# Covariance stage reorganised: sample slots packed in pairs, z layout, covariance matmuls, and the fold of the two halves

A Trainium2 kernel in raw Bass, reviewed for correctness before it was run.

## The reference

~~~python
import numpy as np
import jax
import jax.numpy as jnp
def _softmax(x, axis=-1):
    return jax.nn.softmax(x, axis=axis)
def _gelu(x):
    return jax.nn.gelu(x, approximate=True)
def _silu(x):
    return jax.nn.silu(x)
def _sigmoid(x):
    return jax.nn.sigmoid(x)
def _layernorm(x, axis=-1, eps=1e-5):
    m = jnp.mean(x, axis=axis, keepdims=True)
    v = jnp.var(x, axis=axis, keepdims=True)
    return (x - m) / jnp.sqrt(v + eps)
def _scatter_add(tgt, idx, src, axis=0):
    return tgt.at[idx].add(src)
def _segment_sum(src, seg, n):
    return jax.ops.segment_sum(src, seg, n)
kernel_name = 'mk_conv_seq_d2_conv_nhwc256_95fdbd'
def setup_inputs(seed: int = 0):
    np.random.seed(seed)
    _w = jnp.asarray
    def _rec_inputs():
        import jax
        import jax.numpy as jnp
        _gk = jax.random.key(seed)
        x = -0.0003929 + 0.9999 * jax.random.normal(jax.random.fold_in(_gk, 1), (4, 64, 256, 256), jnp.float32)
        return x
    x = _rec_inputs()
    def _L0_conv_setup():
        import jax, jax.numpy as jnp
        import numpy as np
        import math
        B, D_MODEL, EMB, ORDER, SEQ = (4, 64, 33, 64, 256)
        TARGET, FAST_PCT, SLOW_PCT = (0.01, 0.3, 1.5)
        def _pos_emb(L, emb_dim):
            t = jnp.linspace(0.0, 1.0, L)[None, :, None]
            bands = (emb_dim - 1) // 2
            t_r = jnp.linspace(0.0, L - 1.0, L)[None, :, None]
            w = 2.0 * math.pi * t_r / L
            f = jnp.linspace(0.0001, bands - 1.0, bands)[None, None]
            zc = jnp.exp(-1j * f * w)
            z = jnp.concatenate([t, zc.real, zc.imag], axis=-1)
            return (z.astype(jnp.float32), t.astype(jnp.float32))
        def _implicit_filter(z, w1, b1, w2, b2, w3, b3, wo, freq, t, deltas):
            h = jnp.sin(freq * (z @ w1 + b1))
            h = jnp.sin(freq * (h @ w2 + b2))
            h = jnp.sin(freq * (h @ w3 + b3))
            h = h @ wo
            decay = jnp.exp(-t * jnp.abs(deltas))
            return h * decay
        key = jax.random.key(seed)
        ks = jax.random.split(key, 24)
        z, _ = _pos_emb(SEQ, EMB)
        def lin(k, fan_in, fan_out):
            return jax.random.normal(k, (fan_in, fan_out), jnp.float32) / np.sqrt(fan_in)
        inp = {'x': jax.random.normal(ks[0], (B, D_MODEL, SEQ, SEQ), jnp.float32), 'z': z, 'Xw1': lin(ks[1], EMB, ORDER), 'Xb1': jax.random.normal(ks[2], (ORDER,), jnp.float32) * 0.02, 'Xw2': lin(ks[3], ORDER, ORDER), 'Xb2': jax.random.normal(ks[4], (ORDER,), jnp.float32) * 0.02, 'Xw3': lin(ks[5], ORDER, ORDER), 'Xb3': jax.random.normal(ks[6], (ORDER,), jnp.float32) * 0.02, 'Xwo': lin(ks[7], ORDER, D_MODEL), 'Xfreq': jnp.ones((1, ORDER), jnp.float32), 'Yw1': lin(ks[8], EMB, ORDER), 'Yb1': jax.random.normal(ks[9], (ORDER,), jnp.float32) * 0.02, 'Yw2': lin(ks[10], ORDER, ORDER), 'Yb2': jax.random.normal(ks[11], (ORDER,), jnp.float32) * 0.02, 'Yw3': lin(ks[12], ORDER, ORDER), 'Yb3': jax.random.normal(ks[13], (ORDER,), jnp.float32) * 0.02, 'Ywo': lin(ks[14], ORDER, D_MODEL), 'Yfreq': jnp.ones((1, ORDER), jnp.float32), 'bias': jax.random.normal(ks[15], (D_MODEL,), jnp.float32), 'L': SEQ}
        return inp
    _L0_conv_all = _L0_conv_setup()
    _L0_conv_in = {k: v for k, v in _L0_conv_all.items() if k in ('z', 'Xw1', 'Xb1', 'Xw2', 'Xb2', 'Xw3', 'Xb3', 'Xwo', 'Xfreq', 'Yw1', 'Yb1', 'Yw2', 'Yb2', 'Yw3', 'Yb3', 'Ywo', 'Yfreq', 'bias', )}
    del _L0_conv_all
    def _L1_conv_setup():
        import jax, jax.numpy as jnp
        import numpy as np
        BLOCK = 64
        EPS = 0.01
        N_ITER = 5
        STRIDE = 3
        def _isqrt_newton_schulz(A, num_iters):
            dim = A.shape[0]
            normA = jnp.linalg.norm(A)
            Y = A / normA
            I = jnp.eye(dim, dtype=A.dtype)
            Z = jnp.eye(dim, dtype=A.dtype)
            for _ in range(num_iters):
                T = 0.5 * (3.0 * I - Z @ Y)
                Y = Y @ T
                Z = T @ Z
            return Z / jnp.sqrt(normA)
        key = jax.random.key(seed)
        x = jax.random.normal(key, (32, 64, 256, 256), dtype=jnp.float32)
        return {'x': x}
    _L1_conv_all = _L1_conv_setup()
    _L1_conv_in = {k: v for k, v in _L1_conv_all.items() if k in ()}
    del _L1_conv_all
    return {
        "x": x,
        "L0_conv_z": _L0_conv_in["z"],
        "L0_conv_Xw1": _L0_conv_in["Xw1"],
        "L0_conv_Xb1": _L0_conv_in["Xb1"],
        "L0_conv_Xw2": _L0_conv_in["Xw2"],
        "L0_conv_Xb2": _L0_conv_in["Xb2"],
        "L0_conv_Xw3": _L0_conv_in["Xw3"],
        "L0_conv_Xb3": _L0_conv_in["Xb3"],
        "L0_conv_Xwo": _L0_conv_in["Xwo"],
        "L0_conv_Xfreq": _L0_conv_in["Xfreq"],
        "L0_conv_Yw1": _L0_conv_in["Yw1"],
        "L0_conv_Yb1": _L0_conv_in["Yb1"],
        "L0_conv_Yw2": _L0_conv_in["Yw2"],
        "L0_conv_Yb2": _L0_conv_in["Yb2"],
        "L0_conv_Yw3": _L0_conv_in["Yw3"],
        "L0_conv_Yb3": _L0_conv_in["Yb3"],
        "L0_conv_Ywo": _L0_conv_in["Ywo"],
        "L0_conv_Yfreq": _L0_conv_in["Yfreq"],
        "L0_conv_bias": _L0_conv_in["bias"],
    }
def reference(x, L0_conv_z, L0_conv_Xw1, L0_conv_Xb1, L0_conv_Xw2, L0_conv_Xb2, L0_conv_Xw3, L0_conv_Xb3, L0_conv_Xwo, L0_conv_Xfreq, L0_conv_Yw1, L0_conv_Yb1, L0_conv_Yw2, L0_conv_Yb2, L0_conv_Yw3, L0_conv_Yb3, L0_conv_Ywo, L0_conv_Yfreq, L0_conv_bias):
    import jax
    import jax.numpy as jnp
    def _L0_conv_ref(x, z, Xw1, Xb1, Xw2, Xb2, Xw3, Xb3, Xwo, Xfreq, Yw1, Yb1, Yw2, Yb2, Yw3, Yb3, Ywo, Yfreq, bias, L):
        import jax, jax.numpy as jnp
        import numpy as np
        import math
        B, D_MODEL, EMB, ORDER, SEQ = (4, 64, 33, 64, 256)
        TARGET, FAST_PCT, SLOW_PCT = (0.01, 0.3, 1.5)
        def _pos_emb(L, emb_dim):
            t = jnp.linspace(0.0, 1.0, L)[None, :, None]
            bands = (emb_dim - 1) // 2
            t_r = jnp.linspace(0.0, L - 1.0, L)[None, :, None]
            w = 2.0 * math.pi * t_r / L
            f = jnp.linspace(0.0001, bands - 1.0, bands)[None, None]
            zc = jnp.exp(-1j * f * w)
            z = jnp.concatenate([t, zc.real, zc.imag], axis=-1)
            return (z.astype(jnp.float32), t.astype(jnp.float32))
        def _implicit_filter(z, w1, b1, w2, b2, w3, b3, wo, freq, t, deltas):
            h = jnp.sin(freq * (z @ w1 + b1))
            h = jnp.sin(freq * (h @ w2 + b2))
            h = jnp.sin(freq * (h @ w3 + b3))
            h = h @ wo
            decay = jnp.exp(-t * jnp.abs(deltas))
            return h * decay
        d_model = x.shape[1]
        t = jnp.linspace(0.0, 1.0, L)[None, :, None].astype(jnp.float32)
        max_dec = math.log(TARGET) / FAST_PCT
        min_dec = math.log(TARGET) / SLOW_PCT
        deltas = jnp.linspace(min_dec, max_dec, d_model)[None, None].astype(jnp.float32)
        hx = _implicit_filter(z, Xw1, Xb1, Xw2, Xb2, Xw3, Xb3, Xwo, Xfreq, t, deltas)
        hy = _implicit_filter(z, Yw1, Yb1, Yw2, Yb2, Yw3, Yb3, Ywo, Yfreq, t, deltas)
        k = jnp.einsum('ijk,imk->ijmk', hx, hy)[0]
        k = jnp.transpose(k, (2, 0, 1))
        fft_size = 2 * L
        k_f = jnp.fft.rfft2(k, s=(fft_size, fft_size)) / fft_size
        u_f = jnp.fft.rfft2(x.astype(jnp.float32), s=(fft_size, fft_size))
        y = jnp.fft.irfft2(u_f * k_f, s=(fft_size, fft_size))[..., :L, :L]
        out = y + x * bias[:, None, None]
        return out.astype(x.dtype)
    def _L1_conv_ref(x):
        import jax, jax.numpy as jnp
        import numpy as np
        BLOCK = 64
        EPS = 0.01
        N_ITER = 5
        STRIDE = 3
        def _isqrt_newton_schulz(A, num_iters):
            dim = A.shape[0]
            normA = jnp.linalg.norm(A)
            Y = A / normA
            I = jnp.eye(dim, dtype=A.dtype)
            Z = jnp.eye(dim, dtype=A.dtype)
            for _ in range(num_iters):
                T = 0.5 * (3.0 * I - Z @ Y)
                Y = Y @ T
                Z = T @ Z
            return Z / jnp.sqrt(normA)
        N, C, H, W = x.shape
        B = BLOCK
        x1 = jnp.transpose(x, (1, 0, 2, 3)).reshape(B, -1)
        x1_s = x1[:, ::STRIDE ** 2]
        mean1 = jnp.mean(x1_s, axis=-1, keepdims=True)
        xc = x1 - mean1
        cov = x1_s @ x1_s.T / x1_s.shape[1] + EPS * jnp.eye(B, dtype=x.dtype)
        deconv = _isqrt_newton_schulz(cov, N_ITER)
        out = deconv @ xc
        out = jnp.transpose(out.reshape(C, N, H, W), (1, 0, 2, 3))
        return out
    def _gn(v, G=32, eps=1e-5):
        B_, H_, W_, C_ = v.shape
        g = v.reshape(B_, H_, W_, G, C_ // G)
        m = jnp.mean(g, axis=(1, 2, 4), keepdims=True)
        s = jnp.var(g, axis=(1, 2, 4), keepdims=True)
        return ((g - m) / jnp.sqrt(s + eps)).reshape(v.shape)
    def _ln_c(v, eps=1e-6):
        m = jnp.mean(v, axis=-1, keepdims=True)
        s = jnp.var(v, axis=-1, keepdims=True)
        return (v - m) / jnp.sqrt(s + eps)
    def _ln_t(v, eps=1e-5):
        m = jnp.mean(v, axis=-1, keepdims=True)
        s = jnp.var(v, axis=-1, keepdims=True)
        return (v - m) / jnp.sqrt(s + eps)
    def _to_tokens(v):
        B_, H_, W_, C_ = v.shape
        return v.reshape(B_, H_ * W_, C_)
    def _from_tokens(t, like):
        return t.reshape(like.shape)
    x = _L0_conv_ref(x, L0_conv_z, L0_conv_Xw1, L0_conv_Xb1, L0_conv_Xw2, L0_conv_Xb2, L0_conv_Xw3, L0_conv_Xb3, L0_conv_Xwo, L0_conv_Xfreq, L0_conv_Yw1, L0_conv_Yb1, L0_conv_Yw2, L0_conv_Yb2, L0_conv_Yw3, L0_conv_Yb3, L0_conv_Ywo, L0_conv_Yfreq, L0_conv_bias, 256)
    x = _L1_conv_ref(x)
    return x
_drawn_inputs = setup_inputs
def setup_inputs(seed=0):
    import zlib
    import numpy as np
    out = dict(_drawn_inputs(seed))
    spreads = {'L0_conv_Xfreq': (1.0, 0.6), 'L0_conv_Yfreq': (1.0, 0.6)}
    factors = {'L0_conv_z': 3.814,
     'L0_conv_Xw1': 3.858,
     'L0_conv_Xb1': 8.0,
     'L0_conv_Xw2': 3.776,
     'L0_conv_Xb2': 8.0,
     'L0_conv_Xw3': 3.671,
     'L0_conv_Xb3': 8.0,
     'L0_conv_Xwo': 3.584,
     'L0_conv_Yw1': 3.619,
     'L0_conv_Yb1': 8.0,
     'L0_conv_Yw2': 3.422,
     'L0_conv_Yb2': 8.0,
     'L0_conv_Yw3': 3.61,
     'L0_conv_Yb3': 8.0,
     'L0_conv_Ywo': 3.562}
    for name, (base, spread) in spreads.items():
        noise = np.random.default_rng([zlib.crc32(name.encode()), seed]).standard_normal(out[name].shape)
        drawn = base * np.exp(spread * noise) if base else spread * noise
        out[name] = jnp.asarray(drawn.astype(out[name].dtype))
    for name, factor in factors.items():
        out[name] = (out[name] * factor).astype(out[name].dtype)
    return out
~~~

## The kernel before

This version passed the check below.

~~~python
import math
from contextlib import ExitStack
import concourse.bass as bass
from concourse import mybir
F32 = mybir.dt.float32
F32R = mybir.dt.float32r
I32 = mybir.dt.int32
ALU = mybir.AluOpType
ACT = mybir.ActivationFunctionType
AX_X = mybir.AxisListType.X
P = 128
B, C, S = 4, 64, 256
EMB, ORDER = 33, 64
HB = S // P
IMG = HB * S
STRIDE = 9
GROUPS = -(-S // STRIDE)
N_SAMPLES = -(-(B * S * S) // STRIDE)
EPS = 0.01
N_ITER = 5
PAIRS = B // 2
GLEN = S + P
MAGIC = 1.5 * 2.0 ** 23
TWO_PI = 2 * math.pi
PI_HI = 6.28125
PI_MID = math.floor((TWO_PI - PI_HI) * 2.0 ** 21) / 2.0 ** 21
PI_LO = TWO_PI - PI_HI - PI_MID
PI_BELOW = 3.1415925
MIN_DEC = -math.log(0.01) / 1.5
MAX_DEC = -math.log(0.01) / 0.3
UNROLL = 4
X_SLOTS = 4
TROWS = 4
TILES = PAIRS * (P // TROWS)
T_SLOTS = 16
O_SLOTS = 4
UNITS = 2
def conv_whiten(nc, x, first, hidden, columns, bias, out):
    g_dram = nc.dram_tensor("filters", [2 * C, GLEN], F32, kind="Internal").ap()
    y_dram = nc.dram_tensor("convolved", [C, P, B * IMG], F32, kind="Internal").ap()
    with ExitStack() as ctx:
        def sb(name, shape, dt=F32):
            return ctx.enter_context(nc.sbuf_tensor(name, shape, dt))
        def sem(name):
            return ctx.enter_context(nc.semaphore(name))
        XW, YW, PW = B * IMG, B * IMG, B * HB * GROUPS * STRIDE
        z_cols = (C + 1) * B * HB * GROUPS
        arena_cols = X_SLOTS * XW + 2 * YW + 2 * PW + z_cols
        arena = sb("arena", [P, arena_cols])
        at = 0
        x_sb = [arena[:, at + k * XW:at + (k + 1) * XW] for k in range(X_SLOTS)]
        at += X_SLOTS * XW
        y_sb = [arena[:, at + k * YW:at + (k + 1) * YW] for k in range(2)]
        at += 2 * YW
        masked = [arena[:, at + k * PW:at + (k + 1) * PW].rearrange("p (i w) -> p i w", i=B * HB)
                  for k in range(2)]
        at += 2 * PW
        z_sb = arena[:, at:at + z_cols].rearrange("p (c s) -> p c s", c=C + 1)
        mask_scratch = [arena[:, at + k * YW:at + (k + 1) * YW] for k in range(3)]
        TW = TROWS * IMG
        t_in = [arena[:, k * TW:(k + 1) * TW] for k in range(at // TW)]
        filter_space, block_space, mask = (sb(n, [P, TW]) for n in ("filter_space", "block_space", "mask"))
        t_in += [filter_space[:, :], block_space[:, :], mask[:, :]]
        t_in += [sb(f"t_in_own{k}", [P, TW])[:, :] for k in range(2)]
        early = len(t_in)
        t_out = [arena[:, at + k * TW:at + (k + 1) * TW] for k in range(O_SLOTS)]
        t_in += [arena[:, at + k * TW:at + (k + 1) * TW] for k in range(O_SLOTS, z_cols // TW)]
        assert len(t_in) == T_SLOTS
        assert TW == B * HB * S
        hankel = [block_space[:, k * 2 * S:(k + 1) * 2 * S].rearrange("p (f n) -> p f n", f=2)
                  for k in range(2)]
        t_hi = [sb(f"t_hi{k}", [P, 2, S], F32R) for k in range(2)]
        t_lo = [sb(f"t_lo{k}", [P, 2, S], F32R) for k in range(2)]
        t_f32 = [sb(f"t_f32{k}", [P, 2, P]) for k in range(2)]
        x_hi = [sb(f"x_hi{k}", [P, B, S], F32R) for k in range(2)]
        x_lo = [sb(f"x_lo{k}", [P, B, S], F32R) for k in range(2)]
        v_hi = [sb(f"v_hi{k}", [P, 2, S], F32R) for k in range(2)]
        v_lo = [sb(f"v_lo{k}", [P, 2, S], F32R) for k in range(2)]
        v_f32 = [sb(f"v_f32{k}", [P, 2, S]) for k in range(2)]
        bias_sb = sb("bias_sb", [P, C])
        first_sb = block_space[0:EMB, 4 * S:4 * S + 2 * ORDER + S]
        w_sb = block_space[:, 6 * S:6 * S + 3 * P].rearrange("p (l n) -> p l n", l=3)
        col = sb("col", [P, 4])
        arg, turns, hid, pos_f, pos, decay = (filter_space[:, k * S:(k + 1) * S] for k in range(6))
        pos_i = pos_f.bitcast(I32)
        chan_i, chan = sb("chan_i", [P, 1], I32), sb("chan", [P, 1])
        rate = sb("rate", [P, 1])
        filt = filter_space[:, 6 * S:6 * S + GLEN]
        ident, ident15, ident_eps = (sb(n, [P, P]) for n in ("ident", "ident15", "ident_eps"))
        halves, twice, sums = sb("halves", [P, P]), sb("twice", [P, P]), sb("sums", [P, C + 1])
        cov = sb("cov", [P, P])
        ym = [sb(f"ym{k}", [P, P]) for k in range(2)]
        zm = [sb(f"zm{k}", [P, P]) for k in range(2)]
        rest = at + z_cols // TW * TW
        assert rest + 3 * P <= arena_cols
        sq, tm, dmat = (arena[:, rest + k * P:rest + (k + 1) * P] for k in range(3))
        small = sb("small", [P, 8])
        ps = ctx.enter_context(nc.psum_tensor("ps", [P, 8, S * 2], F32))
        ps_v = [ps[:, 2 * k:2 * k + 2, :] for k in range(2)]
        ps_y = [ps[:, 4 + 2 * k:6 + 2 * k, :] for k in range(2)]
        params_loaded, bias_loaded, w_zeroed = sem("params_loaded"), sem("bias_loaded"), sem("w_zeroed")
        pool_step, ident_ready = sem("pool_step"), sem("ident_ready")
        index_ready, mask_ready = sem("index_ready"), sem("mask_ready")
        pos_ready, f_mm, f_dve, f_sin = sem("pos_ready"), sem("f_mm"), sem("f_dve"), sem("f_sin")
        filt_zeroed, rate_ready = sem("filt_zeroed"), sem("rate_ready")
        decay_ready, filt_ready, filt_stored = sem("decay_ready"), sem("filt_ready"), sem("filt_stored")
        x_loaded = [sem(f"x_loaded{k}") for k in range(X_SLOTS)]
        hankel_loaded = [sem(f"hankel_loaded{k}") for k in range(2)]
        flipped, t_lo_done = sem("flipped"), sem("t_lo_done")
        x_hi_done, x_lo_done = sem("x_hi_done"), sem("x_lo_done")
        v_mm, v_hi_done, v_lo_done = sem("v_mm"), sem("v_hi_done"), sem("v_lo_done")
        y_mm, y_done, masked_done, z_done = sem("y_mm"), sem("y_done"), sem("masked_done"), sem("z_done")
        y_stored = [sem(f"y_stored{k}") for k in range(2)]
        cov_mm, n_mm, n_dve, n_act = sem("cov_mm"), sem("n_mm"), sem("n_dve"), sem("n_act")
        z_last_done = sem("z_last_done")
        sums_ready, d_ready = sem("sums_ready"), sem("d_ready")
        t_loaded = [sem(f"t_loaded{k}") for k in range(T_SLOTS)]
        t_mm = [sem(f"t_mm{u}") for u in range(UNITS)]
        t_act, t_dve = sem("t_act"), sem("t_dve")
        t_stored = [sem(f"t_stored{k}") for k in range(O_SLOTS)]
        def channels(eng, step):
            n = C // UNROLL
            for cc in range(UNROLL):
                step(0, cc)
            with eng.Fori(1, n - 1) as i:
                for cc in range(UNROLL):
                    step(i, cc)
            for cc in range(UNROLL):
                step(n - 1, cc)
        def wait(eng, s, value):
            if not isinstance(value, int) or value > 0:
                eng.wait_ge(s, value)
        def channel(i, cc):
            return i * UNROLL + cc
        def known(i, c):
            return not isinstance(i, int) or 0 <= c < C
        def stored_before(t, k):
            return (t - k % O_SLOTS) * (32 // O_SLOTS)
        def tile_loop(eng, step):
            bodies = TILES // T_SLOTS
            for k in range(T_SLOTS):
                step(k, k, 0)
            with eng.Fori(1, bodies - 1) as j:
                for k in range(T_SLOTS):
                    step(j * T_SLOTS + k, k, j)
            for t in range((bodies - 1) * T_SLOTS, TILES):
                step(t, t % T_SLOTS, t // T_SLOTS)
        def bank(k, u):
            return (k % 2) * 4 + 2 * u
        last_slot = (C - 1) % 2
        per_pair = B * HB // PAIRS
        def masked_pair(pair):
            return masked[last_slot][:, pair * per_pair:(pair + 1) * per_pair, 0:S]
        def y_pair(pair):
            return y_sb[last_slot].rearrange("p (i w) -> p i w", w=S)[:, pair * per_pair:(pair + 1) * per_pair, :]
        def mask_pair(pair):
            return mask[:].rearrange("p (i w) -> p i w", w=S)[:, pair * per_pair:(pair + 1) * per_pair, :]
        def row_block_0(slot):
            return x_sb[slot].rearrange("p (b h w) -> p b h w", b=B, h=HB)[:, :, 0, :]
        block = ctx.enter_context(nc.Block())
        @block.sync
        def _(sp):
            sp.dma_start(first_sb, first).then_inc(params_loaded, 16)
            sp.dma_start(col[:], columns).then_inc(params_loaded, 16)
            sp.wait_ge(w_zeroed, 1)
            for k in range(2):
                h = slice(k * ORDER, (k + 1) * ORDER)
                sp.dma_start(w_sb[h, :, h], hidden[h, :].rearrange("p (l n) -> p l n", l=3)
                             ).then_inc(params_loaded, 16)
            def load_x(i, cc, ahead):
                c = channel(i, cc + ahead)
                if not known(i, c):
                    return
                wait(sp, y_done, PAIRS * (c - X_SLOTS) + PAIRS)
                sp.dma_start(x_sb[(cc + ahead) % X_SLOTS], x[bass.ds(c, 1), :, :].rearrange("o p n -> (o p) n")).then_inc(
                    x_loaded[(cc + ahead) % X_SLOTS], 16)
            def load_hankel(i, cc, ahead):
                c = channel(i, cc + ahead)
                if not known(i, c):
                    return
                k = (cc + ahead) % 2
                wait(sp, flipped, c - 1)
                wait(sp, t_lo_done, c - 1)
                src = bass.AP(tensor=g_dram.tensor, offset=c * GLEN, ap=[[1, P], [C * GLEN, 2], [1, S]])
                sp.dma_start(hankel[k], src).then_inc(hankel_loaded[k], 16)
            def store_y(i, cc, behind):
                c = channel(i, cc - behind)
                if not known(i, c):
                    return
                k = (cc - behind) % 2
                wait(sp, y_done, PAIRS * (c + 1))
                sp.dma_start(y_dram[bass.ds(c, 1), :, :].rearrange("o p n -> (o p) n"), y_sb[k]).then_inc(y_stored[k], 16)
            for c in range(X_SLOTS - 1):
                load_x(0, 0, c)
            sp.dma_start(bias_sb[:], bias.to_broadcast([P, C])).then_inc(bias_loaded, 16)
            sp.wait_ge(filt_ready, 1)
            sp.dma_start(g_dram, filt).then_inc(filt_stored, 16)
            sp.wait_ge(filt_stored, 16)
            load_hankel(0, 0, 0)
            load_hankel(0, 0, 1)
            def step(i, cc):
                load_hankel(i, cc, 2)
                load_x(i, cc, X_SLOTS - 1)
                store_y(i, cc, 1)
            channels(sp, step)
            store_y(C // UNROLL - 1, UNROLL, 1)
            for k in range(2):
                sp.wait_ge(y_stored[k], 16 * (C // 2))
            sp.wait_ge(z_done, C - 1)
            sp.wait_ge(z_last_done, PAIRS)
            sp.wait_ge(y_done, PAIRS * C)
            def load_tile(t, k):
                for b in range(2):
                    src = bass.AP(tensor=y_dram.tensor,
                                  offset=(t - k % PAIRS) * (TROWS * B * IMG // PAIRS) + (k % PAIRS * 2 + b) * IMG,
                                  ap=[[P * B * IMG, C], [B * IMG, TROWS], [1, IMG]])
                    sp.dma_start(t_in[k][b * C:(b + 1) * C, :].rearrange("c (r n) -> c r n", r=TROWS),
                                 src).then_inc(t_loaded[k], 16)
            def store_tile(t, k):
                for b in range(2):
                    dst = bass.AP(tensor=out.tensor,
                                  offset=(t - k % PAIRS) * (TROWS * S // PAIRS) + (k % PAIRS * 2 + b) * C * S * S,
                                  ap=[[S * S, C], [P * S, HB], [1, TROWS * S]])
                    sp.dma_start(dst, t_out[k % O_SLOTS][b * C:(b + 1) * C, :].rearrange(
                        "c (h n) -> c h n", h=HB)).then_inc(t_stored[k % O_SLOTS], 16)
            def tile(t, k, j):
                if not isinstance(t, int) or t + T_SLOTS < TILES:
                    sp.wait_ge(t_mm[UNITS - 1], t + 1)
                    load_tile(t + T_SLOTS, k)
                sp.wait_ge(t_act, t + 1)
                sp.wait_ge(t_dve, t + 1)
                store_tile(t, k)
            for k in range(early):
                load_tile(k, k)
            sp.wait_ge(cov_mm, 1)
            for k in range(early, T_SLOTS):
                load_tile(k, k)
            tile_loop(sp, tile)
            for k in range(O_SLOTS):
                sp.wait_ge(t_stored[k], 32 * (TILES // O_SLOTS))
        @block.gpsimd
        def _(pool):
            n_step = [0]
            def chained(ins):
                n_step[0] += 1
                ins.then_inc(pool_step, 1)
                pool.wait_ge(pool_step, n_step[0])
            def split_x(i, cc, ahead):
                c = channel(i, cc + ahead)
                if not known(i, c):
                    return
                k = (cc + ahead) % 2
                wait(pool, x_hi_done, c + 1)
                nc.gpsimd.tensor_tensor(x_lo[k][:], row_block_0((cc + ahead) % X_SLOTS),
                                        x_hi[k][:].bitcast(F32), ALU.subtract).then_inc(x_lo_done, 1)
            nc.gpsimd.memset(w_sb, 0.0).then_inc(w_zeroed, 1)
            nc.gpsimd.iota(pos_i, pattern=[[-1, S]], base=S - 1, channel_multiplier=0)
            chained(nc.gpsimd.iota(chan_i[:], pattern=[[0, 1]], base=0, channel_multiplier=1))
            nc.gpsimd.tensor_copy(pos, pos_i)
            nc.gpsimd.tensor_copy(chan[:], chan_i[:]).then_inc(pos_ready, 1)
            nc.gpsimd.memset(filt, 0.0).then_inc(filt_zeroed, 1)
            nc.gpsimd.memset(small[:], 0.0).then_inc(filt_zeroed, 1)
            split_x(0, 0, 0)
            nc.gpsimd.iota(mask_scratch[0].bitcast(I32).rearrange("p (b h w) -> p b h w", b=B, h=HB),
                           pattern=[[(S * S) % STRIDE, B], [(S * P) % STRIDE, HB], [1, S]],
                           base=0, channel_multiplier=S % STRIDE).then_inc(index_ready, 1)
            for k in range(2):
                nc.gpsimd.memset(masked[k][:, :, S:], 0.0)
            chained(nc.gpsimd.memset(ident[:], 0.0))
            chained(nc.gpsimd.affine_select(out=ident[:], in_=ident[:], compare_op=ALU.not_equal, fill=1.0,
                                            base=0, pattern=[[-1, P]], channel_multiplier=1))
            nc.gpsimd.tensor_scalar(ident15[:], ident[:], 1.5, None, ALU.mult)
            nc.gpsimd.tensor_scalar(ident_eps[:], ident[:], EPS, None, ALU.mult)
            for k in range(2):
                nc.gpsimd.tensor_copy(twice[0:C, k * C:(k + 1) * C], ident[0:C, 0:C])
            nc.gpsimd.memset(cov[:], 0.0)
            nc.gpsimd.memset(halves[:], 0.5).then_inc(ident_ready, 1)
            nc.gpsimd.memset(z_sb[:, C, :], 1.0).then_inc(ident_ready, 1)
            pool.wait_ge(ident_ready, 2)
            def mask_y(i, cc, behind):
                c = channel(i, cc - behind)
                if not known(i, c):
                    return
                k = (cc - behind) % 2
                wait(pool, y_done, PAIRS * (c + 1))
                wait(pool, z_done, c - 1)
                nc.gpsimd.tensor_tensor(masked[k][:, :, 0:S], y_sb[k].rearrange("p (i w) -> p i w", w=S),
                                        mask[:].rearrange("p (i w) -> p i w", w=S),
                                        ALU.mult).then_inc(masked_done, 1)
            def step(i, cc):
                split_x(i, cc, 1)
                mask_y(i, cc, 1)
            channels(pool, step)
            pool.wait_ge(y_done, PAIRS * C - 1)
            pool.wait_ge(z_done, C - 2)
            nc.gpsimd.tensor_tensor(masked_pair(0), y_pair(0), mask_pair(0), ALU.mult).then_inc(masked_done, 1)
        @block.scalar
        def _(act):
            def flip(i, cc, ahead):
                c = channel(i, cc + ahead)
                if not known(i, c):
                    return
                k = (cc + ahead) % 2
                act.wait_ge(hankel_loaded[k], 16 * (c // 2 + 1) if isinstance(c, int)
                            else 16 * (i * (UNROLL // 2) + (cc + ahead) // 2 + 1))
                wait(act, y_mm, PAIRS * (c - 1))
                wait(act, t_lo_done, c - 1)
                nc.scalar.copy(t_f32[k][:], hankel[k][:, :, :P - 1:-1])
                nc.scalar.copy(t_hi[k][:], hankel[k][:, :, ::-1]).then_inc(flipped, 1)
            def round_x(i, cc, ahead):
                c = channel(i, cc + ahead)
                if not known(i, c):
                    return
                k = (cc + ahead) % X_SLOTS
                act.wait_ge(x_loaded[k], 16 * (c // X_SLOTS + 1) if isinstance(c, int)
                            else 16 * (i + (cc + ahead) // X_SLOTS + 1))
                wait(act, v_mm, PAIRS * (c - 1))
                nc.scalar.copy(x_hi[(cc + ahead) % 2][:], row_block_0(k)).then_inc(x_hi_done, 1)
            def round_v(i, cc, pair):
                q = channel(i, cc) * PAIRS + pair
                wait(act, v_mm, q + 1)
                wait(act, y_mm, q - 1)
                nc.scalar.copy(v_f32[pair][:], ps_v[pair][:, :, S:2 * S])
                nc.scalar.copy(v_hi[pair][:], ps_v[pair][:, :, 0:S]).then_inc(v_hi_done, 1)
            act.wait_ge(rate_ready, 1)
            nc.scalar.activation(decay, pos, ACT.Exp, scale=rate[:]).then_inc(decay_ready, 1)
            round_x(0, 0, 0)
            for layer in range(3):
                act.wait_ge(f_dve, layer + 1)
                nc.scalar.activation(hid, arg, ACT.Sin).then_inc(f_sin, 1)
            flip(0, 0, 0)
            def step(i, cc):
                round_x(i, cc, 1)
                round_v(i, cc, 0)
                flip(i, cc, 1)
                round_v(i, cc, 1)
            channels(act, step)
            act.wait_ge(filt_zeroed, 2)
            nc.scalar.activation(small[:, 7:8], small[:, 7:8], ACT.Sqrt)
            act.wait_ge(n_mm, 1)
            nc.scalar.activation(small[:, 1:2], ps[:, 0, 0:1], ACT.Sqrt).then_inc(n_act, 1)
            act.wait_ge(n_act, 1)
            nc.scalar.activation(small[:, 3:4], small[:, 1:2], ACT.Sqrt).then_inc(n_act, 1)
            act.wait_ge(d_ready, 1)
            def tile(t, k, j):
                act.wait_ge(t_mm[0], t + 1)
                wait(act, t_stored[k % O_SLOTS], stored_before(t, k))
                src = ps[:, bank(k, 0):bank(k, 0) + 2, :].rearrange("p r (h w) -> p r h w", h=HB)
                dst = t_out[k % O_SLOTS].rearrange("p (h r w) -> p r h w", h=HB, r=TROWS)[:, 0:2]
                nc.scalar.activation(dst, src, ACT.Identity, bias=small[:, 6:7]).then_inc(t_act, 1)
            tile_loop(act, tile)
        @block.vector
        def _(dve):
            step_sem = ctx.enter_context(nc.semaphore("dve_step"))
            n_step = [0]
            def chained(ins):
                n_step[0] += 1
                ins.then_inc(step_sem, 1)
                dve.wait_ge(step_sem, n_step[0])
            dve.wait_ge(pos_ready, 1)
            step = (MAX_DEC - MIN_DEC) / (C - 1)
            chained(nc.vector.tensor_scalar(rate[0:C, :], chan[0:C, :], -step, -MIN_DEC, ALU.mult, ALU.add))
            chained(nc.vector.tensor_scalar(rate[C:P, :], chan[C:P, :], -step, C * step - MIN_DEC, ALU.mult, ALU.add))
            nc.vector.tensor_scalar(rate[:], rate[:], 1.0 / (S - 1), None, ALU.mult).then_inc(rate_ready, 1)
            dve.wait_ge(params_loaded, 16 * 4)
            for layer in range(3):
                dve.wait_ge(f_mm, layer + 1)
                chained(nc.vector.tensor_scalar(arg, ps[:, 0, 0:S], col[:, layer:layer + 1], col[:, 3:4],
                                                ALU.add, ALU.mult))
                chained(nc.vector.tensor_scalar(turns, arg, 1.0 / TWO_PI, MAGIC, ALU.mult, ALU.add))
                chained(nc.vector.tensor_scalar(turns, turns, MAGIC, None, ALU.subtract))
                for part in (PI_HI, PI_MID, PI_LO):
                    chained(nc.vector.scalar_tensor_tensor(arg, turns, -part, arg, ALU.mult, ALU.add))
                nc.vector.tensor_scalar(arg, arg, PI_BELOW, -PI_BELOW, ALU.min, ALU.max).then_inc(f_dve, 1)
                dve.wait_ge(f_sin, layer + 1)
            dve.wait_ge(decay_ready, 1)
            chained(nc.vector.tensor_scalar(decay[0:C, :], decay[0:C, :], 1.0 / (2 * S), None, ALU.mult))
            dve.wait_ge(filt_zeroed, 1)
            dve.wait_ge(f_mm, 4)
            nc.vector.tensor_tensor(filt[:, 0:S], ps[:, 0, 0:S], decay, ALU.mult).then_inc(filt_ready, 1)
            dve.wait_ge(index_ready, 1)
            idx, near = mask_scratch[1], mask_scratch[2]
            chained(nc.vector.tensor_copy(idx, mask_scratch[0].bitcast(I32)))
            chained(nc.vector.tensor_scalar(near, idx, 1.0 / STRIDE, MAGIC, ALU.mult, ALU.add))
            chained(nc.vector.tensor_scalar(near, near, MAGIC, float(STRIDE), ALU.subtract, ALU.mult))
            chained(nc.vector.tensor_tensor(idx, idx, near, ALU.subtract))
            nc.vector.tensor_scalar(mask[:], idx, 0.0, None, ALU.is_equal).then_inc(mask_ready, 1)
            def split_v(i, cc, pair):
                q = channel(i, cc) * PAIRS + pair
                wait(dve, v_hi_done, q + 1)
                nc.vector.tensor_tensor(v_lo[pair][:], ps_v[pair][:, :, 0:S],
                                        v_hi[pair][:].bitcast(F32), ALU.subtract).then_inc(v_lo_done, 1)
            def split_t(i, cc, ahead):
                c = channel(i, cc + ahead)
                if not known(i, c):
                    return
                k = (cc + ahead) % 2
                wait(dve, flipped, c + 1)
                nc.vector.tensor_tensor(t_lo[k][:], hankel[k][:, :, ::-1], t_hi[k][:].bitcast(F32),
                                        ALU.subtract).then_inc(t_lo_done, 1)
            def finish_y(i, cc, pair):
                c = channel(i, cc)
                if not known(i, c):
                    return
                q = c * PAIRS + pair
                if pair == 0:
                    stored = 16 * (c // 2) if isinstance(c, int) else 16 * (i * (UNROLL // 2) + cc // 2)
                    wait(dve, y_stored[cc % 2], stored)
                    wait(dve, masked_done, c - 1)
                wait(dve, y_mm, q + 1)
                half = slice(pair * 2 * IMG, (pair + 1) * 2 * IMG)
                nc.vector.scalar_tensor_tensor(y_sb[cc % 2][:, half], x_sb[cc % X_SLOTS][:, half],
                                               bias_sb[:, bass.ds(c, 1)],
                                               ps_y[pair].rearrange("p a n -> p (a n)"),
                                               ALU.mult, ALU.add).then_inc(y_done, 1)
            def sum_masked(i, cc, behind):
                c = channel(i, cc - behind)
                if not known(i, c):
                    return
                wait(dve, masked_done, c + 1)
                nc.vector.tensor_reduce(z_sb[:, bass.ds(c, 1), :].rearrange("p o s -> p (o s)"),
                                        masked[(cc - behind) % 2].rearrange("p i (j u) -> p (i j) u", u=STRIDE),
                                        AX_X, ALU.add).then_inc(z_done, 1)
            split_t(0, 0, 0)
            dve.wait_ge(bias_loaded, 16)
            def step(i, cc):
                split_v(i, cc, 0)
                finish_y(i, cc - 1, 1)
                split_t(i, cc, 1)
                sum_masked(i, cc, 2)
                split_v(i, cc, 1)
                finish_y(i, cc, 0)
            channels(dve, step)
            last = C // UNROLL - 1
            sum_masked(last, UNROLL, 2)
            finish_y(last, UNROLL - 1, 1)
            def sum_pair(pair):
                w = per_pair * GROUPS
                nc.vector.tensor_reduce(z_sb[:, C - 1, pair * w:(pair + 1) * w],
                                        masked[last_slot][:, pair * per_pair:(pair + 1) * per_pair, :].rearrange(
                                            "p i (j u) -> p (i j) u", u=STRIDE),
                                        AX_X, ALU.add).then_inc(z_last_done, 1)
            dve.wait_ge(masked_done, C)
            sum_pair(0)
            dve.wait_ge(y_done, PAIRS * C)
            chained(nc.vector.tensor_tensor(masked_pair(1), y_pair(1), mask_pair(1), ALU.mult))
            sum_pair(1)
            dve.wait_ge(cov_mm, 1)
            nc.vector.tensor_copy(sums[0:C, :], ps[0:C, 0, 0:C + 1]).then_inc(sums_ready, 1)
            dve.wait_ge(cov_mm, 2)
            for k in range(2):
                h = slice(k * C, (k + 1) * C)
                chained(nc.vector.scalar_tensor_tensor(cov[h, h], ps[h, 1, 0:C], 1.0 / N_SAMPLES,
                                                       ident_eps[h, h], ALU.mult, ALU.add))
            nc.vector.tensor_scalar(small[:, 5:6], ps[:, 1, C:C + 1], 1.0 / N_SAMPLES, None, ALU.mult)
            chained(nc.vector.tensor_tensor(sq, cov[:], cov[:], ALU.mult))
            nc.vector.tensor_reduce(small[:, 0:1], sq, AX_X, ALU.add).then_inc(n_dve, 1)
            dve.wait_ge(n_act, 1)
            chained(nc.vector.reciprocal(small[:, 2:3], small[:, 1:2]))
            nc.vector.tensor_scalar(ym[0][:], cov[:], small[:, 2:3], None, ALU.mult).then_inc(n_dve, 1)
            dve.wait_ge(n_act, 2)
            chained(nc.vector.reciprocal(small[:, 4:5], small[:, 3:4]))
            n = 1
            for it in range(N_ITER):
                if it == 0:
                    nc.vector.scalar_tensor_tensor(tm, ym[0][:], -0.5, ident15[:], ALU.mult, ALU.add
                                                   ).then_inc(n_dve, 1)
                else:
                    n += 1
                    dve.wait_ge(n_mm, n)
                    nc.vector.scalar_tensor_tensor(tm, ps[:, 1, 0:P], -0.5, ident15[:], ALU.mult, ALU.add
                                                   ).then_inc(n_dve, 1)
                a = (it + 1) % 2
                if it < N_ITER - 1:
                    n += 1
                    dve.wait_ge(n_mm, n)
                    nc.vector.tensor_copy(ym[a][:], ps[:, 2, 0:P])
                    nc.vector.tensor_copy(zm[a][:], ps[:, 3, 0:P]).then_inc(n_dve, 1)
                else:
                    n += 1
                    dve.wait_ge(n_mm, n)
                    nc.vector.tensor_scalar(dmat, ps[:, 3, 0:P], small[:, 4:5], None, ALU.mult).then_inc(n_dve, 1)
            dve.wait_ge(n_mm, n + 1)
            nc.vector.tensor_scalar(small[:, 6:7], ps[:, 1, 0:1], -1.0, None, ALU.mult).then_inc(d_ready, 1)
            dve.wait_ge(d_ready, 1)
            def tile(t, k, j):
                dve.wait_ge(t_mm[1], t + 1)
                wait(dve, t_stored[k % O_SLOTS], stored_before(t, k))
                src = ps[:, bank(k, 1):bank(k, 1) + 2, :].rearrange("p r (h w) -> p r h w", h=HB)
                dst = t_out[k % O_SLOTS].rearrange("p (h r w) -> p r h w", h=HB, r=TROWS)[:, 2:4]
                nc.vector.tensor_scalar(dst, src, small[:, 6:7], None, ALU.add).then_inc(t_dve, 1)
            tile_loop(dve, tile)
        @block.tensor
        def _(pe):
            mm = nc.tensor.matmul
            pe.wait_ge(params_loaded, 16 * 4)
            mm(ps[:, 0, 0:S], first_sb[:, 0:2 * ORDER], first_sb[:, 2 * ORDER:], start=True, stop=True
               ).then_inc(f_mm, 1)
            for layer in range(3):
                pe.wait_ge(f_sin, layer + 1)
                mm(ps[:, 0, 0:S], w_sb[:, layer, :], hid, start=True, stop=True).then_inc(f_mm, 1)
            pe.wait_ge(filt_ready, 1)
            def toeplitz(o, hi, lo, block1, k, f):
                for im in range(2):
                    for m in range(HB):
                        cols = slice(m * P, (m + 1) * P)
                        wide = o[:, im, m * S:(m + 1) * S]
                        mm(wide, hi[:, im, cols], t_hi[k][:, f, :], start=True, stop=False)
                        mm(wide, hi[:, im, cols], t_lo[k][:, f, :], start=False, stop=False)
                        mm(wide, lo[:, im, cols], t_hi[k][:, f, :], start=False, stop=False)
                        last = mm(o[:, im, m * S + P:(m + 1) * S], block1[:, im, cols], t_f32[k][:, f, :],
                                  start=False, stop=True)
                return last
            def make_v(i, cc, pair):
                c = channel(i, cc)
                if not known(i, c):
                    return
                q = c * PAIRS + pair
                if pair == 0:
                    wait(pe, x_lo_done, c + 1)
                    wait(pe, t_lo_done, c + 1)
                wait(pe, v_lo_done, q - 1)
                images = slice(pair * 2, pair * 2 + 2)
                toeplitz(ps_v[pair], x_hi[cc % 2][:, images, :], x_lo[cc % 2][:, images, :],
                         x_sb[cc % X_SLOTS].rearrange("p (b h w) -> p b h w", b=B, h=HB)[:, images, 1, :],
                         cc % 2, 0).then_inc(v_mm, 1)
            def make_y(i, cc, pair):
                q = channel(i, cc) * PAIRS + pair
                wait(pe, v_lo_done, q + 1)
                wait(pe, y_done, q - 1)
                toeplitz(ps_y[pair], v_hi[pair], v_lo[pair], v_f32[pair], cc % 2, 1).then_inc(y_mm, 1)
            make_v(0, 0, 0)
            def step(i, cc):
                make_v(i, cc, 1)
                make_y(i, cc, 0)
                make_v(i, cc + 1, 0)
                make_y(i, cc, 1)
            channels(pe, step)
            pe.wait_ge(z_done, C - 1)
            pe.wait_ge(ident_ready, 2)
            slots = B * HB * GROUPS
            for s in range(slots):
                if s % (slots // PAIRS) == 0:
                    pe.wait_ge(z_last_done, s // (slots // PAIRS) + 1)
                last = mm(ps[0:C, 0, 0:C + 1], z_sb[:, 0:C, s], z_sb[:, :, s],
                          start=(s == 0), stop=(s == slots - 1))
            last.then_inc(cov_mm, 1)
            pe.wait_ge(sums_ready, 1)
            mm(ps[:, 1, 0:C + 1], twice[0:C, :], sums[0:C, :], start=True, stop=True).then_inc(cov_mm, 1)
            pe.wait_ge(n_dve, 1)
            mm(ps[:, 0, 0:1], halves[:], small[:, 0:1], start=True, stop=True).then_inc(n_mm, 1)
            n = 2
            for it in range(N_ITER):
                a = it % 2
                zz = ident if it == 0 else zm[a]
                if it > 0:
                    n += 1
                    pe.wait_ge(n_dve, n)
                    mm(ps[:, 1, 0:P], zz[:], ym[a][:], start=True, stop=True).then_inc(n_mm, 1)
                n += 1
                pe.wait_ge(n_dve, n)
                if it < N_ITER - 1:
                    mm(ps[:, 2, 0:P], ym[a][:], tm, start=True, stop=True)
                mm(ps[:, 3, 0:P], tm, zz[:], start=True, stop=True).then_inc(n_mm, 1)
            pe.wait_ge(n_dve, n + 1)
            mm(ps[:, 1, 0:1], dmat, small[:, 5:6], start=True, stop=True).then_inc(n_mm, 1)
            pe.wait_ge(d_ready, 1)
            def tile(t, k, j):
                pe.wait_ge(t_loaded[k], 32 * (j + 1))
                for u in range(UNITS):
                    wait(pe, t_dve if u else t_act, t - 1)
                    for r in range(2):
                        row = 2 * u + r
                        last = mm(ps[:, bank(k, u) + r, :], dmat, t_in[k][:, row * IMG:(row + 1) * IMG],
                                  start=True, stop=True)
                    last.then_inc(t_mm[u], 1)
            tile_loop(pe, tile)
def kernel(**inputs):
    import numpy as np
    import concourse.bacc as bacc
    from concourse.bass_utils import run_bass_kernel_spmd
    a = {k: np.asarray(v) for k, v in inputs.items()}
    x = a["x"].reshape(B, C, HB, P, S).transpose(1, 3, 0, 2, 4).reshape(C, P, B * IMG)
    def both(name):
        return np.concatenate([a[f"L0_conv_{n}{name}"].reshape(ORDER, -1) for n in "XY"], axis=0)
    arrays = {
        "x": x,
        "first": np.concatenate([a["L0_conv_Xw1"], a["L0_conv_Yw1"], a["L0_conv_z"][0, ::-1, :].T], axis=1),
        "hidden": np.concatenate([both("w2"), both("w3"), both("wo")], axis=1),
        "columns": np.concatenate([both("b1"), both("b2"), both("b3"), both("freq")], axis=1),
        "bias": a["L0_conv_bias"].reshape(1, C),
    }
    arrays = {k: np.ascontiguousarray(v) for k, v in arrays.items()}
    nc = bacc.Bacc("TRN2", target_bir_lowering=False, num_devices=1)
    aps = [nc.dram_tensor(k, v.shape, mybir.dt.from_np(v.dtype), kind="ExternalInput").ap()
           for k, v in arrays.items()]
    out = nc.dram_tensor("out", [B, C, S, S], F32, kind="ExternalOutput").ap()
    conv_whiten(nc, *aps, out)
    r = run_bass_kernel_spmd(nc, [arrays], core_ids=[0])
    return r.results[0]["out"]
~~~

## The change

The covariance stage multiplied one sample slot at a time, using only 64 of the array's 128 columns as stationary operand. The new version stores the group sums slot-pair-major, with two slots of 64 channels and a column of ones in each 129-wide row, so that 116 full-width matmuls replace 232. The two useful 64x64 diagonal blocks and the column of sums are copied out of PSUM. The existing `twice` matmul then adds both halves and replicates the result over 128 partitions.

~~~diff
--- before.py
+++ after.py
@@ -43,9 +43,10 @@
             return ctx.enter_context(nc.sbuf_tensor(name, shape, dt))
         def sem(name):
             return ctx.enter_context(nc.semaphore(name))
         XW, YW, PW = B * IMG, B * IMG, B * HB * GROUPS * STRIDE
-        z_cols = (C + 1) * B * HB * GROUPS
+        ZPAIRS, ZW = B * HB * GROUPS // 2, 2 * C + 1
+        z_cols = ZPAIRS * ZW
         arena_cols = X_SLOTS * XW + 2 * YW + 2 * PW + z_cols
         arena = sb("arena", [P, arena_cols])
         at = 0
         x_sb = [arena[:, at + k * XW:at + (k + 1) * XW] for k in range(X_SLOTS)]
@@ -54,9 +55,9 @@
         at += 2 * YW
         masked = [arena[:, at + k * PW:at + (k + 1) * PW].rearrange("p (i w) -> p i w", i=B * HB)
                   for k in range(2)]
         at += 2 * PW
-        z_sb = arena[:, at:at + z_cols].rearrange("p (c s) -> p c s", c=C + 1)
+        z_sb = arena[:, at:at + z_cols].rearrange("p (r m) -> p r m", m=ZW)
         mask_scratch = [arena[:, at + k * YW:at + (k + 1) * YW] for k in range(3)]
         TW = TROWS * IMG
         t_in = [arena[:, k * TW:(k + 1) * TW] for k in range(at // TW)]
         filter_space, block_space, mask = (sb(n, [P, TW]) for n in ("filter_space", "block_space", "mask"))
@@ -156,8 +157,10 @@
         def mask_pair(pair):
             return mask[:].rearrange("p (i w) -> p i w", w=S)[:, pair * per_pair:(pair + 1) * per_pair, :]
         def row_block_0(slot):
             return x_sb[slot].rearrange("p (b h w) -> p b h w", b=B, h=HB)[:, :, 0, :]
+        def z_of(c):
+            return z_sb[:, :, 0:2 * C].rearrange("p r (j c) -> p r j c", j=2)[:, :, :, c]
         block = ctx.enter_context(nc.Block())
         @block.sync
         def _(sp):
             sp.dma_start(first_sb, first).then_inc(params_loaded, 16)
@@ -272,11 +275,12 @@
             nc.gpsimd.tensor_scalar(ident15[:], ident[:], 1.5, None, ALU.mult)
             nc.gpsimd.tensor_scalar(ident_eps[:], ident[:], EPS, None, ALU.mult)
             for k in range(2):
                 nc.gpsimd.tensor_copy(twice[0:C, k * C:(k + 1) * C], ident[0:C, 0:C])
+                nc.gpsimd.tensor_copy(twice[C:P, k * C:(k + 1) * C], ident[C:P, C:P])
             nc.gpsimd.memset(cov[:], 0.0)
             nc.gpsimd.memset(halves[:], 0.5).then_inc(ident_ready, 1)
-            nc.gpsimd.memset(z_sb[:, C, :], 1.0).then_inc(ident_ready, 1)
+            nc.gpsimd.memset(z_sb[:, :, 2 * C:], 1.0).then_inc(ident_ready, 1)
             pool.wait_ge(ident_ready, 2)
             def mask_y(i, cc, behind):
                 c = channel(i, cc - behind)
                 if not known(i, c):
@@ -417,10 +421,11 @@
                 c = channel(i, cc - behind)
                 if not known(i, c):
                     return
                 wait(dve, masked_done, c + 1)
-                nc.vector.tensor_reduce(z_sb[:, bass.ds(c, 1), :].rearrange("p o s -> p (o s)"),
-                                        masked[(cc - behind) % 2].rearrange("p i (j u) -> p (i j) u", u=STRIDE),
+                nc.vector.tensor_reduce(z_of(bass.ds(c, 1)).rearrange("p r j o -> p r (j o)"),
+                                        masked[(cc - behind) % 2].rearrange("p i w -> p (i w)").rearrange(
+                                            "p (r j u) -> p r j u", j=2, u=STRIDE),
                                         AX_X, ALU.add).then_inc(z_done, 1)
             split_t(0, 0, 0)
             dve.wait_ge(bias_loaded, 16)
             def step(i, cc):
@@ -434,20 +439,23 @@
             last = C // UNROLL - 1
             sum_masked(last, UNROLL, 2)
             finish_y(last, UNROLL - 1, 1)
             def sum_pair(pair):
-                w = per_pair * GROUPS
-                nc.vector.tensor_reduce(z_sb[:, C - 1, pair * w:(pair + 1) * w],
+                w = ZPAIRS // PAIRS
+                nc.vector.tensor_reduce(z_of(C - 1)[:, pair * w:(pair + 1) * w, :],
                                         masked[last_slot][:, pair * per_pair:(pair + 1) * per_pair, :].rearrange(
-                                            "p i (j u) -> p (i j) u", u=STRIDE),
+                                            "p i w -> p (i w)").rearrange("p (r j u) -> p r j u", j=2, u=STRIDE),
                                         AX_X, ALU.add).then_inc(z_last_done, 1)
             dve.wait_ge(masked_done, C)
             sum_pair(0)
             dve.wait_ge(y_done, PAIRS * C)
             chained(nc.vector.tensor_tensor(masked_pair(1), y_pair(1), mask_pair(1), ALU.mult))
             sum_pair(1)
             dve.wait_ge(cov_mm, 1)
-            nc.vector.tensor_copy(sums[0:C, :], ps[0:C, 0, 0:C + 1]).then_inc(sums_ready, 1)
+            for k in range(2):
+                h = slice(k * C, (k + 1) * C)
+                nc.vector.tensor_copy(sums[h, 0:C], ps[h, 0, h])
+            nc.vector.tensor_copy(sums[:, C:C + 1], ps[:, 0, 2 * C:ZW]).then_inc(sums_ready, 1)
             dve.wait_ge(cov_mm, 2)
             for k in range(2):
                 h = slice(k * C, (k + 1) * C)
                 chained(nc.vector.scalar_tensor_tensor(cov[h, h], ps[h, 1, 0:C], 1.0 / N_SAMPLES,
@@ -537,17 +545,16 @@
                 make_y(i, cc, 1)
             channels(pe, step)
             pe.wait_ge(z_done, C - 1)
             pe.wait_ge(ident_ready, 2)
-            slots = B * HB * GROUPS
-            for s in range(slots):
-                if s % (slots // PAIRS) == 0:
-                    pe.wait_ge(z_last_done, s // (slots // PAIRS) + 1)
-                last = mm(ps[0:C, 0, 0:C + 1], z_sb[:, 0:C, s], z_sb[:, :, s],
-                          start=(s == 0), stop=(s == slots - 1))
+            for r in range(ZPAIRS):
+                if r % (ZPAIRS // PAIRS) == 0:
+                    pe.wait_ge(z_last_done, r // (ZPAIRS // PAIRS) + 1)
+                last = mm(ps[:, 0, 0:ZW], z_sb[:, r, 0:2 * C], z_sb[:, r, :],
+                          start=(r == 0), stop=(r == ZPAIRS - 1))
             last.then_inc(cov_mm, 1)
             pe.wait_ge(sums_ready, 1)
-            mm(ps[:, 1, 0:C + 1], twice[0:C, :], sums[0:C, :], start=True, stop=True).then_inc(cov_mm, 1)
+            mm(ps[:, 1, 0:C + 1], twice[:], sums[:], start=True, stop=True).then_inc(cov_mm, 1)
             pe.wait_ge(n_dve, 1)
             mm(ps[:, 0, 0:1], halves[:], small[:, 0:1], start=True, stop=True).then_inc(n_mm, 1)
             n = 2
             for it in range(N_ITER):
~~~

## The check

The check is the build for the chip, then a run in the instruction-level simulator with its race detector on. The run must end, and the outputs must be finite and agree with the reference within bounds. The ways it can end:

A. it passes
B. a data race: two accesses to the same memory (SBUF, PSUM or DRAM) that nothing orders, a PSUM bank conflict among them
C. a semaphore race: a wait that different increments can meet, or an increment or clear that is not ordered with a wait and can change what the wait sees
D. deadlock or hang: instructions wait on each other for ever, whether the build finds the cycle, the simulator stops, or the run times out
E. NaN or inf turns up in an output or on the way
F. wrong values: finite, but they differ from the reference by more than the check allows
G. a read of memory that was never written or still holds another tile's data, or an access out of bounds
H. the build refuses the kernel: no space, an operand or instruction that the hardware rules do not allow, or a check of the builder such as low-precision accumulation
I. the chip stops the program with an error

## The review, before the run

**Sizes.** `B * HB * GROUPS` is 8·29 = 232, so `ZPAIRS` = 116, `ZW` = 129 and `z_cols` = 14964 (15080 before). `at` is 16464. The arena gives 8 early `t_in` slots, and with the 3 + 2 tensors of their own there are 13. `z_cols // TW` stays 7, giving three late slots and 16 in all, so the assert holds. `rest` lies 14336 columns into z, and 14336 + 384 = 14720 fits in 14964.

**Layout.** A masked slab has 8·261 = 2088 columns, which is 116·2·9. The `"p (r j u)"` view therefore gives slot s = 2r + j. Pairs may cross an image row because 29 is odd, but the slab is contiguous. Half a slab is 1044 = 58·18, so `sum_pair(0)` covers r 0..57 and `sum_pair(1)` covers r 58..115. PE waits for `z_last_done` at r = 0 and r = 58, which matches.

**Uninitialised reads.** Each matmul reads all 129 columns of a row.
- Channels 0..61 come from the loop and channel 62 from `sum_masked(last, UNROLL, 2)`. That is 63 `z_done` increments against `wait_ge(z_done, C - 1)`.
- Channel 63 comes from the two `sum_pair` calls, and column 128 from the pool memset.
- All four blocks of `twice` and all 65 columns of `sums` on 128 partitions are now written.

**Arithmetic.** `ps[0:64, 0, 0:64]` sums the even slots and `ps[64:128, 0, 64:128]` the odd ones. The off-diagonal blocks are ignored. Column 128 holds the sums per half. `twice[p, m]` is 1 where p and m agree modulo 64, so the second matmul adds the halves and replicates them, as `cov[h, h]` and `small[:, 5:6]` expect. Everything stays fp32; only summation order changes.

**Ordering of z.** The ones memset now interleaves with the DVE writes. It precedes `pool.wait_ge(ident_ready, 2)`, which precedes every `mask_y`, and the first `sum_masked` waits for `masked_done`. PE reads rows below 58 while DVE may write rows from 58 up, so the ranges are disjoint. Late `t_in` loads wait for `cov_mm` 1. `sq`, `tm` and `dmat` are written only after `cov_mm` 2.

**PSUM.** The accumulation now covers all four quadrants of bank 0, where the upper 64 partitions last held `ps_v[0]`. The final `make_y` waits for every `v_lo_done`, and each `split_v` follows its `v_hi_done`, so both readers are finished. One group is open, with `start` only at r = 0. Its 129 columns fit the 512-column bank. The `twice` matmul writes bank 1.

**`sums`.** Three DVE copies run and only the last increments `sums_ready`. DVE is strict FIFO, and the passing version already relied on this for `ym` and `zm` under `n_dve`. PE's next write to bank 0 waits for `n_dve` 1, later in DVE order.

**`twice`.** The new copies read `ident` after its chained `affine_select` and precede the counted memsets. Source and destination both start at partition 64. Increment counts are unchanged.

**Operand forms.** The reduce has input [P, 116, 2, 9] and output [P, 116, 2], which is three free dimensions against a four-dimension limit. The dynamic channel offset now steps one element, as `bias_sb[:, bass.ds(c, 1)]` already does.

**Least trusted place.** `z_of(bass.ds(c, 1)).rearrange("p r j o -> p r (j o)")` merges j (step 64, count 2) with o (step 1, count 1). The old merge `"p o s -> p (o s)"` was contiguous in the strict sense (232 = 232·1), so it does not show that a size-1 trailing dimension is exempt. A strict contiguity test would refuse the kernel at build. Ignoring a size-1 dimension is the natural rule, so this probably goes through.

Chances: A 84%, B 3%, C 1%, D 1%, E 1%, F 2%, G 1%, H 6%, I 1%.

Forecast: A.

## The result

The version failed with a data race.

~~~text
RaceCondition: Serialization hazard (Pool instruction with Q7 core 4 reading SBUF partitions 64-79 then Pool instruction with Q7 core 0 reading SBUF partitions 64-79): the earlier instruction is Pool instruction #20 and engine Pool is only synchronized with Pool instructions through #18 when the current instruction issues; two Q7 cores both reading, or both writing, the same 16 SBUF partitions at the same time can corrupt data and hang the Pool engine (seen on trn2 hardware). Make the Pool engine wait for the earlier instruction's completion before it issues the current one.
Earlier instruction:
I-889 :  PL TensorScalarPtr out=[dt.float32@ident_eps_set:[[128, 128], [1, 128]]] in=[dt.float32@ident_set:[[128, 128], [1, 128]], 0.01] op0=AluOpType.mult reverse0=False op1=AluOpType.bypass reverse1=False apply_transpose=False is_tensor_scalar_addr=False is_scalar_tensor_tensor=False is_tensor_tensor_scan=False negate_second_output=False 
Current instruction:
I-891 :  PL TensorCopy out=[dt.float32@twice_set+8192:[[128, 64], [1, 64]]] in=[dt.float32@ident_set+8256:[[128, 64], [1, 64]]] 
~~~

## The repair

A later version passed the same check. Against the failing version:

~~~diff
--- before.py
+++ after.py
@@ -275,10 +275,10 @@
             nc.gpsimd.tensor_scalar(ident15[:], ident[:], 1.5, None, ALU.mult)
             nc.gpsimd.tensor_scalar(ident_eps[:], ident[:], EPS, None, ALU.mult)
             for k in range(2):
-                nc.gpsimd.tensor_copy(twice[0:C, k * C:(k + 1) * C], ident[0:C, 0:C])
-                nc.gpsimd.tensor_copy(twice[C:P, k * C:(k + 1) * C], ident[C:P, C:P])
+                nc.gpsimd.tensor_tensor(twice[:, k * C:(k + 1) * C], ident[:, 0:C], ident[:, C:P], ALU.add)
             nc.gpsimd.memset(cov[:], 0.0)
             nc.gpsimd.memset(halves[:], 0.5).then_inc(ident_ready, 1)
+            pool.wait_ge(mask_ready, 1)
             nc.gpsimd.memset(z_sb[:, :, 2 * C:], 1.0).then_inc(ident_ready, 1)
             pool.wait_ge(ident_ready, 2)
             def mask_y(i, cc, behind):
~~~

## Why

**The fault.** The change added this Pool copy:

`nc.gpsimd.tensor_copy(twice[C:P, k * C:(k + 1) * C], ident[C:P, C:P])`

It is the only instruction in that run of Pool work that starts at partition 64. Its neighbours start at partition 0.

The tool's offsets identify the instruction. `twice_set+8192` is 64·128, so row 64, column 0, which is the trip k = 0. `ident_set+8256` is 64·128 + 64, so row 64, column 64.

**How the message comes about.**
- The last wait Pool makes on its own work before these copies is inside `chained(nc.gpsimd.affine_select(...))`.
- After it come `ident15`, `ident_eps` and the copies, with no wait between them. With `ident_eps` as #20, `ident15` would be #19. That agrees with "only synchronized with Pool instructions through #18".
- `ident_eps` reads all 128 partitions of `ident`, so core 4 reads partitions 64-79.
- The new copy covers 64 partitions starting at 64. By the message, core 0 reads partitions 64-79 for it, so cores are assigned from the instruction's start partition.
- Core 0 may finish its share of `ident_eps` and of the lower copy and begin the upper copy while core 4 is still reading for `ident_eps`.

The data dependency on `ident` was ordered. The clash is between two readers. The old copy `twice[0:C, ...]` started at partition 0, so each core kept its own 16 partitions.

By the same rule the copy's writes to partitions 64-79 of `twice` also clash with core 4 writing `ident_eps`. On the far side, the later full-height `memset(cov[:], 0.0)` follows the last upper copy with no wait. The tool printed neither of these.

**What removes it.** The repair replaces both copies with

`nc.gpsimd.tensor_tensor(twice[:, k * C:(k + 1) * C], ident[:, 0:C], ident[:, C:P], ALU.add)`

It spans 128 partitions from partition 0, so every core serves the same partitions as in its neighbours. The values are the same. For p below 64 only the left half of `ident` can be 1, and for p from 64 up only the right half, so `twice[p, m]` is 1 where p and m agree modulo 64. This is a cure, because the mismatched partition split is gone. Waits before the first and after the last upper copy are a possible alternative, not run.

**The other repair line.** `pool.wait_ge(mask_ready, 1)` has nothing to do with the printed message. By the code it closes a second race.
- `mask_scratch` starts at the same `at` as `z_sb` and covers its first 3·2048 = 6144 columns.
- The old ones lay at columns 64·232 = 14848 and up, clear of the scratch.
- The new ones lie at 129r + 128, and r = 0..46 falls inside it (46·129 + 128 = 6062).
- Nothing ordered that Pool memset against the DVE chain that builds `mask` from the scratch. If the memset goes first, 15 of the ones overwrite integer indices in `mask_scratch[0]`, and DVE overwrites 32 more with `idx` and `near`.
- `mask_ready` rises when DVE's last read of the scratch completes, so the wait orders the two.

**Not settled.** No run with only one of the two repairs is shown. Whether the second race would have been reported next, or what it would have done to the outputs, is therefore not run.

## On a chip

The message says that two Q7 cores reading or writing the same 16 partitions at once "can corrupt data and hang the Pool engine (seen on trn2 hardware)", so harm on a chip is possible. The Trainium skill's GPSIMD Engine Reference supports the lack of ordering, stating that consecutive Pool instructions do not synchronise the cores. Its measured harm is a stale read after another core's write, so for two readers the claim rests on the message alone.

## The review in hindsight

The review forecast A and gave B 3%. The failing step was: "The new copies read `ident` after its chained `affine_select` and precede the counted memsets. Source and destination both start at partition 64." It checked the write-then-read order and took equal start partitions as the end of the matter. It did not compare that start with the unwaited full-height Pool instructions in front, `ident15` and `ident_eps`. The mixed starts and the missing `chained` were visible in the code. That cores count from the start partition is shown only by the message: the GPSIMD Engine Reference says core k owns partitions 16k to 16k+15, and read as absolute that gives no clash.

A second miss was fully visible. "Ordering of z" considered the memset only against the later sums. The line `mask_scratch = [arena[:, at + k * YW:at + (k + 1) * YW] for k in range(3)]` puts the mask scratch over z. Placing the new ones columns against 0..6143 would have exposed the overlap.

The least trusted place, the `(j o)` rearrange, was harmless. The repair keeps it and passes.

## What to carry to other kernels

When a change adds a GpSimd instruction that starts at a partition other than the start of any Pool instruction near it that no completion wait separates from it, adjacent or not, work out which core serves which partitions in each, counting from the instruction's start where, as here, its source and destination start at the same partition. When a layout changes inside a shared arena, recompute the new columns against every alias of that region, because an order that was not needed before may be needed now.
